# A change to a kernel

A Trainium2 kernel in Tile for eight cores. Each change is traced through the code before it is run; then its result is given, and at the end why.

## The inputs

From the reference program:

~~~python
kernel_name = 'mk_decoder_preln_d1_seqx_r8_8033e1'
~~~

The reference program's inputs, by name, type and shape, before any split over the cores:

~~~text
x: bfloat16 [8, 256, 128]
ctx_1024: bfloat16 [8, 1601, 128]
fside_BxS2_0: bfloat16 [8, 1601]
L0_attn_WQ_w: bfloat16 [128, 128]
L0_attn_WQ_b: bfloat16 [128]
L0_attn_WK_w: bfloat16 [128, 128]
L0_attn_WK_b: bfloat16 [128]
L0_attn_WV_w: bfloat16 [128, 128]
L0_attn_WV_b: bfloat16 [128]
L0_attn_Wo_w: bfloat16 [128, 128]
L0_attn_Wo_b: bfloat16 [128]
L0_xattn_wq: bfloat16 [128, 128]
L0_xattn_bq: bfloat16 [128]
L0_xattn_wk: bfloat16 [128, 128]
L0_xattn_bk: bfloat16 [128]
L0_xattn_wv: bfloat16 [128, 128]
L0_xattn_bv: bfloat16 [128]
L0_xattn_wo: bfloat16 [128, 128]
L0_xattn_bo: bfloat16 [128]
L0_ffn_gate_w: bfloat16 [8, 128]
L0_ffn_w_gate: bfloat16 [8, 128, 256]
L0_ffn_w_up: bfloat16 [8, 128, 256]
L0_ffn_w_down: bfloat16 [8, 256, 128]
~~~

## The kernel

This version passes the check below. Parts that the changes do not touch are left out, as marked.

~~~python
import numpy as np
import ml_dtypes
from concourse import mybir, bass
BF = mybir.dt.bfloat16
F16 = mybir.dt.float16
F32 = mybir.dt.float32
ENG = mybir.EngineType
ALU = mybir.AluOpType
ACT = mybir.ActivationFunctionType
SCALE = float(1.0 / np.sqrt(8.0))
SHIFT = 24.0
NEG = -60000.0
B8 = ("core_a", "core_b", "hbm")
def input_shard_spec():
    return {
        "x": (B8, None, None),
        "ctx_1024": (B8, None, None),
        "fside_BxS2_0": (B8, None),
    }
def _tables():
    d = np.arange(128)
    j = d % 8
# ... lines 23 to 40 left out
def kernel(tc, ins, outs):
    nc = tc.nc
    out = outs[0]
    V, S, T, G = nc.vector, nc.scalar, nc.tensor, nc.gpsimd
# ... lines 45 to 53 left out
    ):
        def big():
            return ps.tile([128, 1024], F32, name="big", tag="big", bufs=3)
        def small():
            return ps.tile([128, 512], F32, name="misc", tag="misc", bufs=1)
        def new_acc():
            return ps.tile([128, 512], F32, name="acc", tag="acc", bufs=1)
        ctxm = tc.manual_schedule(engines={ENG.PE, ENG.Activation, ENG.DVE, ENG.Pool, ENG.SP})
        ctxm.__enter__()
        def load(name, src, shape, eng=None, dt=BF):
            t = cp.tile(shape, dt, name=name)
            (eng or nc.sync).dma_start(out=t[:], in_=src)
            return t
        def row(n):
            return ins[n][:].rearrange("(o p) -> o p", o=1)
        def tl(name, shape, dt=F32):
            return cp.tile(shape, dt, name=name)
# ... lines 71 to 83 left out
        G.dma_start(out=vecA[0:1, :], in_=row("L0_attn_WQ_b"))
        G.dma_start(out=vecA[1:2, :], in_=row("L0_attn_WK_b"))
        WK = load("WK", ins["L0_attn_WK_w"][:, :], [128, 128])
        WQ = load("WQ", ins["L0_attn_WQ_w"][:, :], [128, 128])
# ... lines 88 to 90 left out
        WV = load("WV", ins["L0_attn_WV_w"][:, :], [128, 128])
# ... lines 92 to 98 left out
        IB = load("IB", dbf[:, :], [128, 128])
# ... lines 100 to 121 left out
        HIND, BM = tb[:, 896:912], tb[:, 912:928]
        COS, SIN, ROWM = cs[:, 0:256], cs[:, 256:512], cs[:, 512:516]
        def warm(n, cols=512, tag=big):
            p = tag()
            for _ in range(n):
                T.matmul(out=p[:, 0:cols], lhsT=zt[:, 0:128], rhs=zt[:, 0:cols], start=True, stop=True, skip_group_check=True)
        wz = new_acc()
        def dm(n, cols=128):
            for _ in range(n):
                T.matmul(out=wz[:, 0:cols], lhsT=zt[:, 0:128], rhs=zt[:, 0:cols], start=True, stop=True, skip_group_check=True)
# ... lines 132 to 136 left out
        KP = tl("KP", [128, 2, 128], BF)
        K13 = tl("K13", [128, 128], BF)
        VP = tl("VP", [128, 8, 2, 9], BF)
        def ln_stats(src, tag):
            mv = wp.tile([128, 2], F32, name="mv" + tag, tag="mv", bufs=3)
            r2 = wp.tile([128, 1], F32, name="r2" + tag, tag="r2", bufs=3)
            ln_into(mv, r2, src, tag)
            return mv, r2
        def ln_into(mv, r2, src, tag):
            st = wp.tile([128, 6], F32, name="st" + tag, tag="st")
            V.bn_stats(out=st[:], in_=src)
            V.bn_aggr(out=mv[:], in_=st[:])
            V.tensor_scalar(out=mv[:, 1:2], in0=mv[:, 1:2], scalar1=1e-5, scalar2=None, op0=ALU.add)
            G.tensor_tensor(out=r2[:], in0=mv[:, 1:2], in1=nhalf[:], op=ALU.pow)
        def ln_apply(src, mv, r2, tag):
            xn = wp.tile([128, 128], F16, name="xn" + tag, tag="xn")
            V.tensor_scalar(out=xn[:], in0=src, scalar1=mv[:, 0:1], scalar2=r2[:], op0=ALU.subtract, op1=ALU.mult)
            return xn
        def transpose_to(dst, src, eng=None):
            p = ps.tile([128, 128], F16, name="tp", tag="misc", bufs=1)
            T.transpose(out=p[:], in_=src, identity=I16)
            if eng is S:
                S.copy(out=dst, in_=p[:])
            else:
                V.tensor_copy(out=dst, in_=p[:])
        WT = tl("WT", [128, 640], BF)
# ... lines 163 to 168 left out
        T.matmul(out=wt[:, 0:256], lhsT=WK[:], rhs=tb[:, 0:256], start=True, stop=True)
# ... lines 170 to 172 left out
        T.matmul(out=wt2[:, 0:256], lhsT=WQ[:], rhs=tb[:, 0:256], start=True, stop=True)
        S.copy(out=WT[:, 256:512], in_=wt2[:, 0:256])
        m = small()
        T.matmul(out=m[:, 0:2], lhsT=vecA[0:2, :], rhs=I16[0:2, 0:2], start=True, stop=True)
        xn = [None, None]
        xn[0] = ln_apply(x_sb[:, 0, :], *ln[0], "a0")
        V.tensor_copy(out=bqk[:], in_=m[:, 0:2])
        prs = [None, None]
        def qkv_T(c):
            transpose_to(xnT[:, c * 128 : (c + 1) * 128], xn[c][:])
        def qkv_bias(c):
            pr = prs[c] = big()
            for i, (mat, b) in enumerate([(I16, 1), (I16, 0), (PERM, 1), (PERM, 0)]):
                o = (i // 2) * 512 + (i % 2) * 128
                T.matmul(out=pr[:, o : o + 128], lhsT=mat, rhs=bqk[:, b : b + 1].to_broadcast([128, 128]), start=i % 2 == 0, stop=False, skip_group_check=True)
        def qkv_proj(c):
            pr = prs[c]
            cc = slice(c * 128, (c + 1) * 128)
            for i, w in enumerate([0, 2, 1, 3]):
                o = (i // 2) * 512 + (i % 2) * 128
                T.matmul(out=pr[:, o : o + 128], lhsT=WT[:, w * 128 : (w + 1) * 128], rhs=xnT[:, cc], start=False, stop=True, skip_group_check=True)
        rope = tl("rope", [128, 2, 2, 128], F16)
        Qc = [tl(f"qc{c}", [128, 4, 128], F16) for c in range(2)]
        def qkv_rope(c):
            cc = slice(c * 128, (c + 1) * 128)
            pr = prs[c]
            ta = wp.tile([128, 2, 128], F32, name="ta")
            tb2 = wp.tile([128, 2, 128], F32, name="tb2")
            cb = COS[:, cc].unsqueeze(1).to_broadcast([128, 2, 128])
            sb = SIN[:, cc].unsqueeze(1).to_broadcast([128, 2, 128])
            V.tensor_tensor(out=ta[:], in0=pr[:, 0:256].rearrange("p (i q) -> p i q", i=2), in1=cb, op=ALU.mult)
            V.tensor_tensor(out=tb2[:], in0=pr[:, 512:768].rearrange("p (i q) -> p i q", i=2), in1=sb, op=ALU.mult)
            V.tensor_tensor(out=rope[:, c], in0=ta[:], in1=tb2[:], op=ALU.add)
            V.tensor_tensor(out=Qc[c][:], in0=rope[:, c, 1, :].unsqueeze(1).to_broadcast([128, 4, 128]), in1=HM3, op=ALU.mult)
        def qkv_v(c):
            vp = small()
            T.matmul(out=vp[:, 0:128], lhsT=xnT[:, c * 128 : (c + 1) * 128], rhs=WT[:, 512:640], start=True, stop=True)
            S.copy(out=vself[:, c, :, 0:8], in_=vp[:, 0:128].rearrange("p (h j) -> p h j", h=16))
        def s_mask(sc):
            for u in range(2):
                T.matmul(out=sc[:, u * 512 : (u + 1) * 512], lhsT=I16, rhs=MASK.unsqueeze(1).to_broadcast([128, 4, 128]), start=True, stop=False)
        def s_scores(sc, c, kt, half):
            for u in range(2):
                r = slice(64 * half + 32 * u, 64 * half + 32 * u + 32)
                T.matmul(out=sc[:, u * 512 : (u + 1) * 512], lhsT=rope[r, kt, 0, :], rhs=Qc[c][r].rearrange("p i q -> p (i q)"), start=kt != c, stop=True)
        def s_exp(sc):
            P = pp.tile([128, 1024], BF, name="P", tag="P")
            S.activation(P[:], sc[:], ACT.Exp, scale=SCALE)
            return P
        def s_av(acc, P, kt, half, first):
            for hh in range(8):
                h = half * 8 + hh
                T.matmul(out=acc[:, h * 10 : h * 10 + 10], lhsT=P[:, hh * 128 : (hh + 1) * 128], rhs=vself[:, kt, h, :], start=first and hh == 0, stop=True, skip_group_check=True)
        xb = tl("xb", [128, 2, 128])
        bo2 = tl("bo2", [128, 128])
# ... lines 228 to 230 left out
        xb2 = tl("xb2", [128, 2, 128])
        yc = [tl(f"y{c}", [128, 128], BF) for c in range(2)]
        every = [tl(f"every{c}", [64, 8, 2, 128], BF) for c in range(2)]
        def exchange(c):
            with tc.collective(replica_groups=[list(range(8))], shared_outs=[every[c][:]], sems=1) as cc:
                (recv,) = cc.sems
                cc.remote_dma_broadcast_einops(every[c][:], yc[c][:], remote_sem=recv, repeat="R (p t) f -> S p R t f", sizes={"t": 2})
                cc.wait_inc(recv, 16, acquire=[every[c][:]])
            nc.sync.dma_start(out=out[:, c * 128 : (c + 1) * 128, :].rearrange("r (p t) f -> p r (t f)", t=2), in_=every[c][:].rearrange("p r t f -> p r (t f)"))
        QX = [tl(f"qx{c}", [128, 4, 128], F16) for c in range(2)]
        okt = tl("okt", [128, 4, 2, 16], BF)
        def fin(acc, w, base, wT, dst, tag, k, at=None, spare=None):
            st = {"at": at}
            def f1():
                r = wp.tile([128, 16], F32, name="rc" + tag, tag="rc")
                a3 = acc[:, 0 : 16 * w].rearrange("p (h j) -> p h j", h=16)
                V.reciprocal(out=r[:], in_=a3[:, :, 8])
                at = st["at"] = wp.tile([128, 16, 8], F16, name="at" + tag, tag="at")
                V.tensor_tensor(out=at[:], in0=a3[:, :, 0:8], in1=r[:].unsqueeze(2).to_broadcast([128, 16, 8]), op=ALU.mult)
                G.tensor_scalar(out=okt[:, k, 0, :], in0=r[:], scalar1=1e-30, scalar2=1.0, op0=ALU.is_ge, op1=ALU.mult)
                G.tensor_scalar(out=okt[:, k, 1, :], in0=r[:], scalar1=1e30, scalar2=1.0, op0=ALU.is_le, op1=ALU.mult)
            def f2():
                st["aT"] = wp.tile([128, 128], F16, name="aT" + tag, tag="aT")
                transpose_to(st["aT"][:], st["at"][:].rearrange("p h j -> p (h j)"))
            def f3():
                o = spare() if spare else small()[:, 0:128]
                T.matmul(out=o, lhsT=st["aT"][:], rhs=wT, start=spare is None, stop=True, skip_group_check=True)
                V.tensor_tensor(out=dst, in0=base, in1=o, op=ALU.add)
            return [f1, f2, f3]
        def to_q(c):
            st = {}
            def q1():
                st["ln"] = ln_stats(x1[:, c, :], f"b{c}")
            def q2():
                st["xn"] = ln_apply(x1[:, c, :], *st["ln"], f"b{c}")
            def xb_():
                G.tensor_tensor(out=xb2[:, c, :], in0=x1[:, c, :], in1=bo2[:], op=ALU.add)
            def q3():
                st["xT"] = wp.tile([128, 128], F16, name="x1T", tag="x1T")
                transpose_to(st["xT"][:], st["xn"][:])
            def q4():
                q = small()
                T.matmul(out=q[:, 0:128], lhsT=wq[:], rhs=st["xT"][:], start=True, stop=True)
                V.scalar_tensor_tensor(out=QX[c][:], in0=q[:, 0:128].unsqueeze(1).to_broadcast([128, 4, 128]), scalar=colB[:, 2:3], in1=HM3, op0=ALU.add, op1=ALU.mult)
            return [q1, q2, q3, q4, xb_]
        ctxT = tl("ctxT", [128, 14, 128], BF)
        KTr = tl("KTr", [128, 14, 128], BF)
        KTM = tl("KTM", [128, 4, 1536], BF)
        VX = tl("VX", [128, 12, 16, 9], BF)
# ... lines 280 to 282 left out
        def kv(b, ev=None, tag="misc", tag3="misc"):
            cT = ctxT[:, b * 4 : b * 4 + 4, :].rearrange("p t k -> p (t k)")
            kr = KTr[:, b * 4 : b * 4 + 4, :].rearrange("p t k -> p (t k)")
            def k1():
                p = ps.tile([128, 4, 128], BF, name="ctp", tag=tag, bufs=1)
                for t in range(4):
                    T.transpose(out=p[:, t, :], in_=ctxn[:, b * 4 + t, :], identity=IB[:])
                V.tensor_copy(out=ctxT[:, b * 4 : b * 4 + 4, :], in_=p[:])
            def k2():
                p = ps.tile([128, 512], F32, name="kvp", tag=tag, bufs=1) if ev is None else big()[:, 0:512]
                T.matmul(out=p[:], lhsT=wk[:], rhs=cT, start=True, stop=True)
                if ev is S:
                    S.activation(kr, p[:], ACT.Identity, bias=colB[:, 1:2])
                else:
                    V.tensor_scalar(out=kr, in0=p[:], scalar1=colB[:, 1:2], scalar2=None, op0=ALU.add)
            def km(g, eng):
                def f():
                    o = KTM[:, g, b * 512 : (b + 1) * 512]
                    if eng is V:
                        V.tensor_scalar(out=o, in0=kr, scalar1=ROWM[:, g : g + 1], scalar2=None, op0=ALU.mult)
                    else:
                        G.tensor_scalar(out=o, in0=kr, scalar1=ROWM[:, g : g + 1], scalar2=1.0, op0=ALU.mult, op1=ALU.mult)
                return f
            def k3():
                p = ps.tile([128, 512], F32, name="kvp", tag=tag3, bufs=1)
                for t in range(4):
                    T.matmul(out=p[:, t * 128 : (t + 1) * 128], lhsT=ctxT[:, b * 4 + t, :], rhs=wv[:], start=True, stop=True, skip_group_check=True)
                V.tensor_tensor(
                    out=VX[:, b * 4 : b * 4 + 4, :, 0:8], in0=p[:].rearrange("p (t h j) -> p t h j", t=4, h=16),
                    in1=wf[:, b * 4 : b * 4 + 4].unsqueeze(2).unsqueeze(3).to_broadcast([128, 4, 16, 8]), op=ALU.mult,
                )
            return k1, k2, km, k3
        def kv_tail():
            st = {}
            def t1():
                p = ps.tile([128, 128], BF, name="ctp2", tag="misc", bufs=1)
                T.transpose(out=p[:, 0:65], in_=ctxn[0:65, 12, :], identity=IB[0:65, 0:65])
                V.tensor_copy(out=ctxT[:, 12, :].rearrange("p (s k) -> p s k", s=2), in_=p[:, 0:64].unsqueeze(1).to_broadcast([128, 2, 64]))
                V.tensor_copy(out=ctxT[:, 13, :], in_=p[:, 64:65].to_broadcast([128, 128]))
            def t2():
                p = small()
                T.matmul(out=p[:, 0:65], lhsT=wk[:], rhs=ctxT[:, 12:14, :].rearrange("p t k -> p (t k)")[:, 64:129], start=True, stop=True)
                V.tensor_scalar(out=KTr[:, 12, 0:65], in0=p[:, 0:65], scalar1=colB[:, 1:2], scalar2=None, op0=ALU.add)
                for pr_ in range(2):
                    for s_ in range(2):
                        g = pr_ + 2 * s_
                        G.tensor_copy(out=KP[32 * g : 32 * g + 32, pr_, 64 * s_ : 64 * s_ + 64], in_=KTr[32 * g : 32 * g + 32, 12, 0:64])
                V.tensor_scalar(out=K13[:, 0:16], in0=HIND, scalar1=KTr[:, 12, 64:65], scalar2=None, op0=ALU.mult)
            def t3():
                p = small()
                for t in (12, 13):
                    T.matmul(out=p[:, (t - 12) * 128 : (t - 11) * 128], lhsT=ctxT[:, t, :], rhs=wv[:], start=True, stop=True, skip_group_check=True)
                T.matmul(out=p[:, 256:264], lhsT=gw[:], rhs=I16[0:8, 0:8], start=True, stop=True, skip_group_check=True)
                p3 = p[:, 0:256].rearrange("p (t h j) -> p t h j", t=2, h=16)
                V.tensor_scalar(out=VP[0:64, :, 0, 0:8], in0=p3[0:64, 0, 0:8, :], scalar1=wf[0:64, 12:13], scalar2=None, op0=ALU.mult)
                V.tensor_scalar(out=VP[64:128, :, 1, 0:8], in0=p3[64:128, 0, 8:16, :], scalar1=wf[64:128, 12:13], scalar2=None, op0=ALU.mult)
                V.scalar_tensor_tensor(out=V13[:, :, 0:8], in0=p3[:, 1, :, :], scalar=wf[:, 13:14], in1=BM.unsqueeze(2).to_broadcast([128, 16, 8]), op0=ALU.mult, op1=ALU.mult)
                V.tensor_copy(out=gwT[:], in_=p[:, 256:264])
            return [t1, t2, t3]
# ... lines 342 to 345 left out
        def rope_a(c):
            cc = slice(c * 128, (c + 1) * 128)
            ta = wp.tile([128, 2, 128], F32, name="ta")
            V.tensor_tensor(out=ta[:], in0=prs[c][:, 0:256].rearrange("p (i q) -> p i q", i=2), in1=COS[:, cc].unsqueeze(1).to_broadcast([128, 2, 128]), op=ALU.mult)
            return ta
        def rope_b(c):
            cc = slice(c * 128, (c + 1) * 128)
            tb2 = wp.tile([128, 2, 128], F32, name="tb2")
            V.tensor_tensor(out=tb2[:], in0=prs[c][:, 512:768].rearrange("p (i q) -> p i q", i=2), in1=SIN[:, cc].unsqueeze(1).to_broadcast([128, 2, 128]), op=ALU.mult)
            return tb2
        def rope_c(c, ta, tb2):
            V.tensor_tensor(out=rope[:, c], in0=ta[:], in1=tb2[:], op=ALU.add)
        def rope_d(c):
            V.tensor_tensor(out=Qc[c][:], in0=rope[:, c, 1, :].unsqueeze(1).to_broadcast([128, 4, 128]), in1=HM3, op=ALU.mult)
        def vproj(c, eng):
            vp = small()
            T.matmul(out=vp[:, 0:128], lhsT=xnT[:, c * 128 : (c + 1) * 128], rhs=WT[:, 512:640], start=True, stop=True)
            eng(out=vself[:, c, :, 0:8], in_=vp[:, 0:128].rearrange("p (h j) -> p h j", h=16))
# ... lines 364 to 369 left out
        tb0 = rope_b(0)
        T.matmul(out=wt2[:, 0:128], lhsT=WV[:], rhs=I16, start=True, stop=True, skip_group_check=True)
        S.copy(out=WT[:, 512:640], in_=wt2[:, 0:128])
        xn[1] = ln_apply(x_sb[:, 1, :], *ln[1], "a1")
# ... lines 374 to 378 left out
        tp1 = ps.tile([128, 128], F16, name="tp", tag="misc", bufs=1)
        T.transpose(out=tp1[:], in_=xn[1][:], identity=I16)
        rope_c(0, ta0, tb0)
        V.tensor_copy(out=xnT[:, 128:256], in_=tp1[:])
# ... lines 383 to 388 left out
        kb0 = kv(0, S, "acc")
        m = small()
        T.matmul(out=m[:, 0:4], lhsT=vecB[0:4, :], rhs=I16[0:4, 0:4], start=True, stop=True)
        ta1 = rope_a(1)
        tb1 = rope_b(1)
        V.tensor_copy(out=colB[:], in_=m[:, 0:4])
        bvr = tl("bvr", [128, 2, 128], BF)
        G.tensor_tensor(out=bvr[:, 0, :], in0=ones[:], in1=colB[:, 0:1].to_broadcast([128, 128]), op=ALU.mult)
        rope_c(1, ta1, tb1)
        m = small()
        T.matmul(out=m[:, 0:128], lhsT=Wo[:], rhs=I16, start=True, stop=True)
        V.tensor_copy(out=WoT[:], in_=m[:, 0:128])
        rope_d(1)
        kb0[0]()
        bo1 = tl("bo1", [128, 128])
        m = small()
        T.matmul(out=m[:, 0:128], lhsT=ones[0:1, :], rhs=ro1[:], start=True, stop=False)
        T.matmul(out=m[:, 0:128], lhsT=bvr[:, 0, :], rhs=WoT[:], start=False, stop=True)
        V.tensor_copy(out=bo1[:], in_=m[:, 0:128])
        def dp(n):
            for _ in range(n):
                T.matmul(out=prs[1][:, 0:128], lhsT=zt[:, 0:128], rhs=zt[:, 0:128], start=True, stop=True, skip_group_check=True)
        G.tensor_tensor(out=xb[:], in0=x_sb[:], in1=bo1[:].unsqueeze(1).to_broadcast([128, 2, 128]), op=ALU.add)
        G.tensor_tensor(out=bvr[:, 1, :], in0=ones[:], in1=colB[:, 3:4].to_broadcast([128, 128]), op=ALU.mult)
        s1 = [(0, 0), (0, 1), (1, 0), (1, 1)]
        sc1 = [None] * 4
        P1 = [None] * 4
        def sc_alloc(i):
            sc1[i] = big()
            if s1[i][0] == 1:
                s_mask(sc1[i])
        def sc_emit(i):
            kt, h = s1[i]
            s_scores(sc1[i], 1, kt, h)
# ... lines 423 to 447 left out
        kb0[2](0, V)()
        V.tensor_scalar(out=wf[:], in0=wl[:], scalar1=1e-20, scalar2=None, op0=ALU.add)
        G.tensor_copy(out=VX[:, :, :, 8], in_=wf[:, 0:12].unsqueeze(2).to_broadcast([128, 12, 16]))
        q0[2]()
        sc_emit(3)
# ... lines 453 to 455 left out
        def busy(n):
            for _ in range(n):
                T.matmul(out=sc_pre[:, 0:128], lhsT=zt[:, 0:128], rhs=zt[:, 0:128], start=True, stop=True, skip_group_check=True)
        q0[3]()
        acc = new_acc()
# ... lines 461 to 474 left out
        def bo2_():
            m = small()
            T.matmul(out=m[:, 0:128], lhsT=ones[0:1, :], rhs=ro2[:], start=True, stop=False)
            T.matmul(out=m[:, 0:128], lhsT=bvr[:, 1, :], rhs=wo[:], start=False, stop=True)
            V.tensor_copy(out=bo2[:], in_=m[:, 0:128])
            q0[4]()
            G.tensor_copy(out=VP[0:64, :, 0, 8], in_=wf[0:64, 12:13].to_broadcast([64, 8]))
            G.tensor_copy(out=VP[64:128, :, 1, 8], in_=wf[64:128, 12:13].to_broadcast([64, 8]))
            V.tensor_scalar(out=V13[:, :, 8], in0=BM, scalar1=wf[:, 13:14], scalar2=None, op0=ALU.mult)
        accs = [None, None]
        a_first = [True, True]
        def grp_scores(c, lhs):
            q = QX[c][:].rearrange("p i q -> p (i q)")
            sc = big()
            for u in range(2):
                T.matmul(out=sc[:, u * 512 : (u + 1) * 512], lhsT=lhs[u], rhs=q, start=True, stop=True)
            return sc
        def item(c, kind, t=0, half=0):
            if kind == "g":
                lhs = [KTM[:, 2 * half + u, t * 128 : (t + 1) * 128] for u in range(2)]
            else:
                lhs = [KP[:, 0, :], KP[:, 1, :]]
            return (c, kind, t, half, lhs)
        def av(it, P):
# ... lines 499 to 502 left out
            if kind == "g":
                for hh in range(8):
                    h = half * 8 + hh
                    T.matmul(out=acc[:, h * 9 : h * 9 + 9], lhsT=P[:, hh * 128 : (hh + 1) * 128], rhs=VX[:, t, h, :], start=a_first[c], stop=True, skip_group_check=True)
                    a_first[c] = False
            else:
                a4 = acc[:, 0:144].rearrange("p (s h j) -> p h s j", s=2, h=8)
                for h in range(8):
                    T.matmul(out=a4[:, h, :, :], lhsT=P[:, h * 128 : (h + 1) * 128], rhs=VP[:, h, :, :], start=False, stop=True, skip_group_check=True)
        def odd(c):
            st = {}
            def f():
                st["sc"] = small()
                for k in range(4):
                    T.matmul(out=st["sc"][:, 0:128], lhsT=K13[:], rhs=QX[c][:, k, :], start=k == 0, stop=k == 3)
            def f2():
                st["P"] = wp.tile([128, 128], BF, name="P13", tag="P13")
                S.activation(st["P"][:], st["sc"][:, 0:128], ACT.Exp, scale=SCALE)
            def g():
                T.matmul(out=accs[c][:, 0:144], lhsT=st["P"][:], rhs=V13[:].rearrange("p h j -> p (h j)"), start=False, stop=True, skip_group_check=True)
            return [f, f2, g]
        def ffn_pieces(c, last):
            st = {}
            def prep1():
                st["ln"] = ln_stats(x2[:, c, :], f"c{c}")
            def again():
                ln_into(*st["ln"], x2[:, c, :], f"d{c}")
            def prep2():
                st["xn"] = ln_apply(x2[:, c, :], *st["ln"], f"c{c}")
            def prep3():
                xT = st["xT"] = wp.tile([128, 128], F16, name="x3T", tag="x3T")
                transpose_to(xT[:], st["xn"][:])
                st["hT"] = wp.tile([128, 16, 128], BF, name="hT", tag="hT")
                st["th"] = {}
                st["gu"] = {}
            def route1():
                p = small()[:, 0:8] if last else accs[1][:, 144:152]
                T.matmul(out=p, lhsT=st["xT"][:], rhs=gwT[:], start=last, stop=True, skip_group_check=True)
                lg = st["lg"] = wp.tile([128, 8], F32, name="lg", tag="lg")
                V.tensor_copy(out=lg[:], in_=p)
                m8 = st["m8"] = wp.tile([128, 8], F32, name="m8", tag="m8")
                V.max(out=m8[:], in_=lg[:])
                z = wp.tile([128, 8], F32, name="z", tag="z")
                V.tensor_scalar(out=z[:], in0=lg[:], scalar1=m8[:, 0:1], scalar2=None, op0=ALU.subtract)
                st["z"] = z
            def route1b():
                ex = st["ex"] = wp.tile([128, 8], F32, name="ex", tag="ex")
                S.activation(ex[:], st["z"][:], ACT.Exp)
            def route_t():
                t_ = st["t"] = wp.tile([128, 8], F32, name="tz", tag="tz")
                S.activation(t_[:], st["z"][:], ACT.Tanh, scale=0.5)
            def route_r():
                d = st["d"] = wp.tile([128, 8], F32, name="dz", tag="dz")
                V.tensor_scalar(out=d[:], in0=st["t"][:], scalar1=-1.0, scalar2=1.0, op0=ALU.mult, op1=ALU.add)
                V.reciprocal(out=st["d"][:], in_=st["d"][:])
            def route_x():
                ex = st["ex"] = wp.tile([128, 8], F32, name="ex", tag="ex")
                Z = st["Z"] = wp.tile([128, 1], F32, name="Z", tag="Z")
                V.scalar_tensor_tensor(out=ex[:], in0=st["t"][:], scalar=1.0, in1=st["d"][:], op0=ALU.add, op1=ALU.mult, accum_out=Z[:])
            def route_z():
                Z = st["Z"] = wp.tile([128, 1], F32, name="Z", tag="Z")
                V.reduce_sum(out=Z[:], in_=st["ex"][:], axis=mybir.AxisListType.X)
            def route_c():
                cw = st["cw"] = wp.tile([128, 8], F32, name="cw", tag="cw")
                sm = st["sm"] = wp.tile([128, 1], F32, name="sm", tag="sm")
                V.scalar_tensor_tensor(out=cw[:], in0=st["lg"][:], scalar=st["m8"][:, 1:2], in1=st["ex"][:], op0=ALU.is_ge, op1=ALU.mult, accum_out=sm[:])
            def route_e():
                V.scalar_tensor_tensor(out=st["sm"][:], in0=st["Z"][:], scalar=1e-20, in1=st["sm"][:], op0=ALU.mult, op1=ALU.add)
            def route_i():
                rs = st["rs"] = wp.tile([128, 1], F32, name="rs", tag="rs")
                V.reciprocal(out=rs[:], in_=st["sm"][:])
            def route_w():
                V.tensor_scalar(out=st["cw"][:], in0=st["cw"][:], scalar1=st["rs"][:], scalar2=1.0 if last else 0.5, op0=ALU.mult, op1=ALU.mult)
            def route2():
                for f in ((route_t, route_r, route_x) if last else (route_z,)) + (route_c, route_e, route_i, route_w):
                    f()
            def mm2(p):
                def f():
                    gu = st["gu"][p] = small()
                    for part, w in enumerate((wg, wu)):
                        for fh in range(2):
                            o = part * 256 + fh * 128
                            T.matmul(out=gu[:, o : o + 128], lhsT=w[:, p, fh::2], rhs=st["xT"][:], start=True, stop=True, skip_group_check=True)
                return f
            def act2(p):
                def f():
                    th = st["th"][p] = wp.tile([128, 256], F32, name="th2", tag="th2", bufs=2)
                    S.activation(th[:], st["gu"][p][:, 0:256], ACT.Tanh, scale=0.5)
                return f
            def mul2(p):
                def f():
                    th, gu = st["th"][p], st["gu"][p]
                    V.scalar_tensor_tensor(out=th[:], in0=th[:], scalar=1.0, in1=gu[:, 0:256], op0=ALU.add, op1=ALU.mult)
                    V.tensor_tensor(out=st["hT"][:, p * 2 : p * 2 + 2, :].rearrange("p k q -> p (k q)"), in0=th[:], in1=gu[:, 256:512], op=ALU.mult)
                return f
            def gmm(qd):
                def f():
                    if qd < 3:
                        t_ = big()
                        st["g", qd], st["u", qd] = t_[:, 0:512], t_[:, 512:1024]
                    else:
                        st["g", qd], st["u", qd] = new_acc()[:], small()[:]
                    for w, o_ in ((wg, st["g", qd]), (wu, st["u", qd])):
                        for k in range(4):
                            e, fh = (qd * 4 + k) // 2, k % 2
                            T.matmul(out=o_[:, k * 128 : (k + 1) * 128], lhsT=w[:, e, fh::2], rhs=st["xT"][:], start=True, stop=True, skip_group_check=True)
                return f
            def act(qd):
                def f():
                    if qd == 3:
                        ub = wp.tile([128, 512], BF, name="ub", tag="ub")
                        S.copy(out=ub[:], in_=st["u", qd])
                        st["u", qd] = ub[:]
                    th = st["th"][qd] = wp.tile([128, 512], BF if qd == 3 else F32, name="th", tag=f"th{qd}")
                    S.activation(th[:], st["g", qd], ACT.Silu)
                return f
            def mul(qd):
                def f():
                    V.tensor_tensor(
                        out=st["hT"][:, qd * 4 : qd * 4 + 4, :].rearrange("p k q -> p (k q)"), in0=st["th"][qd][:],
                        in1=st["u", qd], op=ALU.mult,
                    )
                return f
            def down(qd, tailq=False):
                def f():
                    if last and qd == 3:
                        yo = [new_acc()[:, 0:128], big()[:, 0:128]]
                    else:
                        y_ = st["y_", qd] = big() if tailq or last else small()
                        yo = [y_[:, 0:128], y_[:, 128:256]]
                    for e2 in range(2):
                        e = qd * 2 + e2
                        for fh in range(2):
                            T.matmul(out=yo[e2], lhsT=st["hT"][:, e * 2 + fh, :], rhs=wd[:, e, fh, :], start=fh == 0, stop=fh == 1, skip_group_check=True)
                    st["yo", qd] = yo
                return f
            def comb2(qd):
                def f():
                    y3 = st["y_", qd][:, 0:256].rearrange("p (e d) -> p e d", e=2)
                    cur = st.get("c2")
                    dst = wp.tile([128, 2, 128], F32, name="yt", tag="yt")
                    V.tensor_tensor(out=dst[:], in0=y3, in1=st["cw"][:, 2 * qd : 2 * qd + 2].unsqueeze(2).to_broadcast([128, 2, 128]), op=ALU.mult)
                    if qd == 0:
                        G.tensor_tensor(out=dst[:, 0, :], in0=dst[:, 0, :], in1=x2[:, c, :], op=ALU.add)
                    else:
                        G.tensor_tensor(out=dst[:], in0=dst[:], in1=cur[:], op=ALU.add)
                    st["c2"] = dst
                    if qd == 3:
                        G.tensor_tensor(out=yc[c][:], in0=dst[:, 0, :], in1=dst[:, 1, :], op=ALU.add)
                return f
            def comb(qd, only=(0, 1)):
                if not last:
                    return comb2(qd)
                def f():
                    yo = st["yo", qd]
                    for e2 in only:
                        e = qd * 2 + e2
                        cur = st.get("c", x2[:, c, :])
                        dst = wp.tile([128, 128], F32, name="ya", tag="ya0")[:]
                        V.scalar_tensor_tensor(out=dst, in0=yo[e2], scalar=st["cw"][:, e : e + 1], in1=cur, op0=ALU.mult, op1=ALU.add)
                        st["c"] = dst
                return f
            def scal(qd, only=(0, 1)):
                def f():
                    for e2 in only:
                        t_ = st["sc", qd * 2 + e2] = wp.tile([128, 128], BF, name="ys", tag="ys", bufs=6)
                        S.activation(t_[:], st["yo", qd][e2], ACT.Copy, scale=st["cw"][:, qd * 2 + e2 : qd * 2 + e2 + 1])
                return f
            def accu(es, first=False, end=False):
                def f():
                    if first:
                        st["ysum"] = small()
                    for i, e in enumerate(es):
                        T.matmul(out=st["ysum"][:, 0:128], lhsT=IB[:], rhs=st["sc", e][:], start=first and i == 0, stop=end and i == len(es) - 1)
                return f
            def fin_y():
                V.tensor_tensor(out=yc[c][:], in0=st["c"], in1=st["ysum"][:, 0:128], op=ALU.add)
            return dict(st=st, again=again, prep1=prep1, prep2=prep2, prep3=prep3, route1=route1, route1b=route1b, route2=route2, rt=dict(t=route_t, r=route_r, x=route_x, c=route_c, e=route_e, i=route_i, w=route_w), mm2=mm2, act2=act2, mul2=mul2, gmm=gmm, act=act, mul=mul, down=down, comb=comb, scal=scal, accu=accu, fin_y=fin_y)
        def seq(*fs_):
            def f():
                for g in fs_:
                    g()
            return f
        items = []
        hooks = {}
        for c in range(2):
            base = len(items)
            its = [item(c, "g", t, h) for t in range(12) for h in range(2)]
            its.insert(20, item(c, "p"))
            items += its
            o = odd(c)
            at_ = (13, 19)[c]
            hooks.setdefault(at_, []).append(o[0])
            hooks.setdefault(at_ + 3, []).append(o[1])
            hooks.setdefault((20, 33)[c], []).append(o[2])
        def hook(i, *f):
            hooks.setdefault(i, []).extend(f)
        scs = {}
        scs[0] = sc_pre
        scs[1] = sc_2
        scs[2] = grp_scores(0, items[2][4])
        q1 = to_q(1)
        kb1, kb2 = kv(1), kv(2)
        for i, kb in ((0, kb1), (6, kb2)):
            hook(i, kb[0])
            hook(i + 1, kb[1], kb[2](0, V), kb[2](1, V), kb[2](2, G), kb[2](3, G))
            hook(i + 3, kb[3])
        hook(2, f1[1])
        hook(4, f1[2], q1[0])
        hook(5, q1[1])
        for i, f in enumerate(kv_tail()):
            hook(10 + i, f)
        hook(16, q1[2])
        hook(17, q1[3])
        hook(18, bo2_, q1[4])
        n = len(items)
        B = n // 2
        F0 = ffn_pieces(0, False)
        def x0fin():
            x0 = fin(accs[0], 9, xb2[:, 0, :], wo[:], x2[:, 0, :], "x0", 2, spare=lambda: accs[1][:, 152:280])
            hook(B, x0[1])
            hook(B + 1, x0[2], F0["prep1"])
            hook(B + 2, F0["prep2"])
            x0[0]()
        hook(B - 1, x0fin)
        hook(B + 3, F0["prep3"])
        hook(B + 4, F0["route1"])
        hook(B + 6, F0["route1b"])
        hook(B + 7, F0["route2"])
        late = []
        b = B + 5
        for qd in range(4):
            for pp_ in range(2):
                p = 2 * qd + pp_
                hook(b, F0["mm2"](p))
                hook(b + 1, F0["act2"](p), F0["mul2"](p))
                b += 2
            if b < n - 2:
                hook(b, F0["down"](qd), F0["comb"](qd))
                b += 1
            else:
                late.append(qd)
        nxt = 3
        for i in range(n):
            it = items[i]
            P = pp.tile([128, 1024], BF, name="P", tag="P")
            S.activation(P[:], scs.pop(i)[:], ACT.Exp, scale=SCALE)
            while nxt < n and nxt <= i + (3 if i < B + 5 else 2):
                scs[nxt] = grp_scores(items[nxt][0], items[nxt][4])
                nxt += 1
# ... lines 753 to 757 left out
        def slow_path():
            sp = {}
            def t(name, shape, dt=F32):
                return wp.tile(shape, dt, name=name, tag=name, bufs=1)
# ... lines 762 to 765 left out
            V.tensor_copy(out=lw[64:65, 12:13], in_=lw[64:65, 13:14])
            p = small()
            T.matmul(out=p[0:14, 0:128], lhsT=lw[:], rhs=i32_[:], start=True, stop=True)
            lwT = t("zlwT", [14, 128])
            V.tensor_scalar(out=lwT[:], in0=p[0:14, 0:128], scalar1=1.0 / SCALE, scalar2=None, op0=ALU.mult)
            DW = t("zDW", [14, 14, 128])
            V.tensor_tensor(out=DW[:], in0=lwT[:].unsqueeze(1).to_broadcast([14, 14, 128]), in1=i32_[0:14, 0:14].unsqueeze(2).to_broadcast([14, 14, 128]), op=ALU.mult)
            DWf = DW[:].rearrange("p t k -> p (t k)")
            o32 = t("zo32", [14, 128])
            V.memset(o32[:], 1.0)
            KTf = KTr[:].rearrange("p t k -> p (t k)")
            def softmax(sc, n):
                mx = t("zmx", [128, 1])
                V.reduce_max(out=mx[:], in_=sc, axis=mybir.AxisListType.X)
                V.tensor_scalar(out=mx[:], in0=mx[:], scalar1=-SCALE, scalar2=None, op0=ALU.mult)
                P = t("zP", [128, 1664], F16)
                den = t("zden", [128, 1])
                S.activation(P[:, 0:n], sc, ACT.Exp, scale=SCALE, bias=mx[:], accum_out=den[:])
                V.reciprocal(out=den[:], in_=den[:])
                return P, den
            def pT(P, j, rows):
                pt = ps.tile([128, 128], F16, name="tp", tag="misc", bufs=1)
                T.transpose(out=pt[0:rows, :], in_=P[:, j * 128 : j * 128 + rows], identity=I16)
                q = t("zPT", [128, 128], F16)
                V.tensor_copy(out=q[0:rows, :], in_=pt[0:rows, :])
                return q
            for c in range(2):
                at = t("zat", [128, 16, 8], F16)
                with tc.For_i(0, 16, 1) as h:
                    qh = t("zqh", [128, 128], F16)
                    V.tensor_tensor(out=qh[:], in0=rope[:, c, 1, :], in1=HIND[:, bass.ds(h, 1)].to_broadcast([128, 128]), op=ALU.mult)
                    sc = big()
                    n = 128 * (c + 1)
                    T.matmul(out=sc[:, c * 128 : n], lhsT=MASK, rhs=I16, start=True, stop=False, skip_group_check=True)
                    for j in range(c + 1):
                        T.matmul(out=sc[:, j * 128 : (j + 1) * 128], lhsT=qh[:], rhs=rope[:, j, 0, :], start=False, stop=True, skip_group_check=True)
                    P, den = softmax(sc[:, 0:n], n)
                    o = new_acc()
                    for j in range(c + 1):
# ... lines 805 to 812 left out
                QU = t("zqu", [128, 128], F16)
                V.tensor_tensor(out=QU[:], in0=QX[c][:, 0, :], in1=QX[c][:, 1, :], op=ALU.add)
                for k in (2, 3):
                    V.tensor_tensor(out=QU[:], in0=QU[:], in1=QX[c][:, k, :], op=ALU.add)
                with tc.For_i(0, 16, 1) as h:
                    qh = t("zqh", [128, 128], F16)
                    V.tensor_tensor(out=qh[:], in0=QU[:], in1=HIND[:, bass.ds(h, 1)].to_broadcast([128, 128]), op=ALU.mult)
                    sl = t("zs", [128, 1792])
                    with tc.For_i(0, 7, 1) as j:
                        sc = small()
                        cols = bass.ds(j * 256, 256)
                        T.matmul(out=sc[:, 0:256], lhsT=qh[:], rhs=KTf[:, cols], start=True, stop=False)
                        T.matmul(out=sc[:, 0:256], lhsT=o32[:], rhs=DWf[:, cols], start=False, stop=True)
                        V.tensor_copy(out=sl[:, cols], in_=sc[:, 0:256])
                    P, den = softmax(sl[:, 0:1601], 1601)
                    o = t("zo", [128, 128])
                    V.memset(o[:], 0.0)
                    V.memset(P[:, 1601:1664], 0.0)
                    with tc.For_i(0, 13, 1) as j:
                        pt = ps.tile([128, 128], F16, name="tp", tag="misc", bufs=1)
# ... lines 833 to 836 left out
                        T.matmul(out=po[:, 0:128], lhsT=q[:], rhs=ctxn[:, bass.ds(j, 1), :].rearrange("p o d -> p (o d)"), start=True, stop=True)
                        V.tensor_tensor(out=o[:], in0=o[:], in1=po[:, 0:128], op=ALU.add)
                    g = t("zg", [128, 128], F16)
                    V.tensor_scalar(out=g[:], in0=o[:, 0:128], scalar1=den[:], scalar2=None, op0=ALU.mult)
                    gT = t("zgT", [128, 128], F16)
                    transpose_to(gT[:], g[:])
                    p = small()
                    T.matmul(out=p[:, 0:8], lhsT=gT[:], rhs=wv[:, bass.ds(h * 8, 8)], start=True, stop=True)
                    V.tensor_copy(out=at[:, bass.ds(h, 1), :].rearrange("p o j -> p (o j)"), in_=p[:, 0:8])
                for f in fin(None, 9, xb2[:, c, :], wo[:], x2[:, c, :], f"z{c}", 0, at)[1:]:
                    f()
            for c in range(2):
                yz = t("zyz", [128, 128])
                F = ffn_pieces(c, True)
                for k in ("prep1", "prep2", "prep3", "route1", "route2"):
                    F[k]()
                V.tensor_copy(out=yz[:], in_=x2[:, c, :])
                with tc.For_i(0, 8, 1) as e:
                    gu = big()
                    for fh in range(2):
                        for k, w in enumerate((wg, wu)):
                            T.matmul(out=gu[:, (2 * k + fh) * 128 : (2 * k + fh + 1) * 128], lhsT=w[:, bass.ds(e, 1), fh::2].rearrange("p o f -> p (o f)"), rhs=F["st"]["xT"][:], start=True, stop=True, skip_group_check=True)
                    th = t("zth", [128, 256])
                    S.activation(th[:], gu[:, 0:256], ACT.Silu)
                    hh = t("zhh", [128, 2, 128], BF)
                    V.tensor_tensor(out=hh[:].rearrange("p f q -> p (f q)"), in0=th[:], in1=gu[:, 256:512], op=ALU.mult)
                    po = small()
                    for fh in range(2):
                        T.matmul(out=po[:, 0:128], lhsT=hh[:, fh, :], rhs=wd[:, bass.ds(e, 1), fh, :].rearrange("p o d -> p (o d)"), start=fh == 0, stop=fh == 1)
                    V.scalar_tensor_tensor(out=yz[:], in0=po[:, 0:128], scalar=F["st"]["cw"][:, bass.ds(e, 1)], in1=yz[:], op0=ALU.mult, op1=ALU.add)
                G.tensor_copy(out=yc[c][:], in_=yz[:])
        xf = fin(accs[1], 9, xb2[:, 1, :], wo[:], x2[:, 1, :], "x1", 3)
        S.activation(tiny[:, 1:2], tiny[:, 0:1], ACT.Silu)
        F1 = ffn_pieces(1, True)
        xf[0]()
        for qd in late:
            F0["down"](qd, True)()
        warm(8, 128)
        xf[1]()
        warm(6, 128)
        xf[2]()
        pm = new_acc()
        T.matmul(out=pm[0:1, 0:128], lhsT=ones[:, 0:1], rhs=okt[:].rearrange("p k o h -> p (k o h)"), start=True, stop=True)
        F1["prep1"]()
        for qd in late:
            F0["comb"](qd)()
        warm(20, 128)
        F1["prep2"]()
        fl = tl("fl", [1, 2])
        fli = tl("fli", [1, 1], mybir.dt.int32)
        V.tensor_reduce(out=fl[:, 0:1], in_=pm[0:1, 0:128], axis=mybir.AxisListType.X, op=ALU.min)
        F1["prep3"]()
        V.tensor_scalar(out=fli[:], in0=fl[:, 0:1], scalar1=127.5, scalar2=None, op0=ALU.is_lt)
        warm(6, 128)
        gmm, act, mul, down, comb, scal, accu = (F1[k] for k in ("gmm", "act", "mul", "down", "comb", "scal", "accu"))
        rt = F1["rt"]
        F1["route1"]()
        gmm(0)()
        rt["t"]()
        rt["r"]()
        rt["x"]()
        act(0)()
        gmm(1)()
        act(1)()
        mul(0)()
        gmm(2)()
        act(2)()
        rt["c"]()
        rt["e"]()
        mul(1)()
        gmm(3)()
        act(3)()
        rt["i"]()
        mul(2)()
        rt["w"]()
        down(0)()
        down(1)()
        mul(3)()
        scal(0)()
        comb(1)()
        down(2)()
        scal(2)()
        down(3)()
        accu((0, 1, 4, 5), first=True)()
        scal(3, (0,))()
        comb(3, (1,))()
        accu((6,), end=True)()
        F1["fin_y"]()
        v = nc.values_load(fli[0:1, 0:1], engines=[ENG.PE, ENG.Activation, ENG.DVE, ENG.Pool, ENG.SP], min_val=0, max_val=1)
        with tc.If(v != 0, preferred_fallthrough_block=False):
            slow_path()
        exchange(0)
        exchange(1)
        ctxm.__exit__(None, None, None)
~~~

## The check

Each version is built for the chip and then run in the instruction-level simulator with its race detector on. The run must end, and the outputs must be finite and agree with the reference within bounds. A version can fail by a data race, a semaphore race, a deadlock, NaN or inf, wrong values, a read of memory that it has not written, or a refusal by the build. The simulator fills memory that was never written with NaN and refuses most reads of bytes that still belong to an earlier tile. Tile gives a tile its slot at its first write; tiles of one tag take their slots in the order in which the code first writes them, while other ready work may be reordered; a deadlock over slots is found when the kernel is built.

## Change 1, to the kernel above

~~~diff
--- before.py
+++ after.py
@@ -539,11 +539,11 @@
                 p = small()[:, 0:8] if last else accs[1][:, 144:152]
                 T.matmul(out=p, lhsT=st["xT"][:], rhs=gwT[:], start=last, stop=True, skip_group_check=True)
                 lg = st["lg"] = wp.tile([128, 8], F32, name="lg", tag="lg")
+                m8 = st["m8"] = wp.tile([128, 8], F32, name="m8", tag="m8")
+                V.max(out=m8[:], in_=p)
+                z = wp.tile([128, 8], F32, name="z", tag="z")
+                V.tensor_scalar(out=z[:], in0=p, scalar1=m8[:, 0:1], scalar2=None, op0=ALU.subtract)
                 V.tensor_copy(out=lg[:], in_=p)
-                m8 = st["m8"] = wp.tile([128, 8], F32, name="m8", tag="m8")
-                V.max(out=m8[:], in_=lg[:])
-                z = wp.tile([128, 8], F32, name="z", tag="z")
-                V.tensor_scalar(out=z[:], in0=lg[:], scalar1=m8[:, 0:1], scalar2=None, op0=ALU.subtract)
                 st["z"] = z
             def route1b():
                 ex = st["ex"] = wp.tile([128, 8], F32, name="ex", tag="ex")
@@ -576,6 +576,13 @@
             def route2():
                 for f in ((route_t, route_r, route_x) if last else (route_z,)) + (route_c, route_e, route_i, route_w):
                     f()
+            def route_p():
+                Zs = wp.tile([128, 1], F32, name="Zs", tag="Zs")
+                G.tensor_scalar(out=Zs[:], in0=st["Z"][:], scalar1=1e-20, scalar2=1.0, op0=ALU.mult, op1=ALU.mult)
+                st["Zs"] = Zs
+            def route_d():
+                G.tensor_tensor(out=st["sm"][:], in0=st["sm"][:], in1=st["Zs"][:], op=ALU.add)
+                G.tensor_tensor(out=st["cw"][:], in0=st["cw"][:], in1=st["sm"][:].to_broadcast([128, 8]), op=ALU.divide)
             def mm2(p):
                 def f():
                     gu = st["gu"][p] = small()
@@ -625,7 +632,10 @@
                 return f
             def down(qd, tailq=False):
                 def f():
-                    if last and qd == 3:
+                    if last and qd == 0:
+                        st["m"] = small()
+                        yo = [st["m"][:, 0:128], st["m"][:, 128:256]]
+                    elif last and qd == 3:
                         yo = [new_acc()[:, 0:128], big()[:, 0:128]]
                     else:
                         y_ = st["y_", qd] = big() if tailq or last else small()
@@ -671,13 +681,13 @@
             def accu(es, first=False, end=False):
                 def f():
                     if first:
-                        st["ysum"] = small()
+                        st["ysum"] = st["m"][:, 256:384]
                     for i, e in enumerate(es):
-                        T.matmul(out=st["ysum"][:, 0:128], lhsT=IB[:], rhs=st["sc", e][:], start=first and i == 0, stop=end and i == len(es) - 1)
+                        T.matmul(out=st["ysum"], lhsT=IB[:], rhs=st["sc", e][:], start=first and i == 0, stop=end and i == len(es) - 1, skip_group_check=True)
                 return f
             def fin_y():
-                V.tensor_tensor(out=yc[c][:], in0=st["c"], in1=st["ysum"][:, 0:128], op=ALU.add)
-            return dict(st=st, again=again, prep1=prep1, prep2=prep2, prep3=prep3, route1=route1, route1b=route1b, route2=route2, rt=dict(t=route_t, r=route_r, x=route_x, c=route_c, e=route_e, i=route_i, w=route_w), mm2=mm2, act2=act2, mul2=mul2, gmm=gmm, act=act, mul=mul, down=down, comb=comb, scal=scal, accu=accu, fin_y=fin_y)
+                V.tensor_tensor(out=yc[c][:], in0=st["c"], in1=st["ysum"], op=ALU.add)
+            return dict(st=st, again=again, prep1=prep1, prep2=prep2, prep3=prep3, route1=route1, route1b=route1b, route2=route2, rt=dict(t=route_t, r=route_r, x=route_x, c=route_c, e=route_e, i=route_i, w=route_w, p=route_p, d=route_d), mm2=mm2, act2=act2, mul2=mul2, gmm=gmm, act=act, mul=mul, down=down, comb=comb, scal=scal, accu=accu, fin_y=fin_y)
         def seq(*fs_):
             def f():
                 for g in fs_:
@@ -895,6 +905,7 @@
         rt["t"]()
         rt["r"]()
         rt["x"]()
+        rt["p"]()
         act(0)()
         gmm(1)()
         act(1)()
@@ -902,22 +913,21 @@
         gmm(2)()
         act(2)()
         rt["c"]()
-        rt["e"]()
+        rt["d"]()
         mul(1)()
         gmm(3)()
         act(3)()
-        rt["i"]()
         mul(2)()
-        rt["w"]()
         down(0)()
         down(1)()
         mul(3)()
         scal(0)()
         comb(1)()
         down(2)()
-        scal(2)()
+        scal(2, (0,))()
+        comb(2, (1,))()
         down(3)()
-        accu((0, 1, 4, 5), first=True)()
+        accu((0, 1, 4), first=True)()
         scal(3, (0,))()
         comb(3, (1,))()
         accu((6,), end=True)()
~~~

### Trace

1. The diff, in order:
 - `route1`: `V.max` and the `z` subtraction read PSUM `p` instead of SBUF `lg`; the copy to `lg` moves last. Tags `m8`, `z`, `lg`; `p` is tag `misc` (last) or `accs[1][:, 144:152]`.
 - New `route_p`, `route_d` on Pool: new tile `Zs`, in-place writes to `sm` and `cw`.
 - `down`: for `last and qd == 0`, a `small()` tile `st["m"]` replaces a `big()`; `yo` is columns 0:128 and 128:256.
 - `accu`, `fin_y`: `ysum` becomes `st["m"][:, 256:384]`, with `skip_group_check=True`.
 - The returned dict gains `p` and `d`.
 - Tail: `rt["p"]` added, `rt["d"]` replaces `e`, `i`, `w`; expert 5 moves from `scal`/`accu` to `comb(2, (1,))`.

2. `route1`. Writer of `p`: the `gwT` matmul just above. Readers in order: `V.max(out=m8[:], in_=p)`, `V.tensor_scalar(out=z[:], in0=p, scalar1=m8[:, 0:1], ...)`, `V.tensor_copy(out=lg[:], in_=p)`. Each has one PSUM tensor input; the pointer scalar `m8` is in SBUF. The Trainium skill allows VectorE to read PSUM and bars only a second PSUM tensor input. `m8` is written before `z` reads it, and `lg` before `route_c` reads it. The values are the same fp32 numbers.

3. For F0, `p` shares a bank with the running `accs[1]`. Could PE's following attention matmuls into that bank meet the three V reads? The three reads are emitted together, before any later matmul of the hook loop, and dependencies are tracked by bank, so PE waits on the last of them. The start flag for F0 is still `start=last`, that is False, so no bits change. The cost is time only.

4. `route_p`. `G.tensor_scalar(out=Zs[:], in0=st["Z"][:], scalar1=1e-20, scalar2=1.0, ...)` reads `Z`, written by `accum_out=Z[:]` in `route_x`. The tail calls `rt["x"]()` and then `rt["p"]()`, so `st["Z"]` exists and is written. Operands are SBUF [128, 1]; the form is that of the printed G `okt` instructions. `Zs` is a 4-byte-per-partition tile, with one writer and one reader.

5. `route_d`. It reads `sm` and `cw`, both written by `route_c` on V (`accum_out=sm[:]`, `out=cw[:]`), then Pool computes `sm + Zs` and `cw / sm`. `rt["c"]` precedes `rt["d"]`. The second Pool instruction reads `sm` from the first: each Q7 core owns the same 16 partitions in both, and the tracked dependency covers it anyway. Is `ALU.divide` legal there? All operands are SBUF fp32, Pool already runs `tensor_tensor` with `ALU.pow` and with a [128, 1] broadcast. The Trainium skill does not list Pool's ALU operations, so a small doubt about refusal remains.

6. Arithmetic. Formerly `sm = Z*1e-20 + sm`, `rs = 1/sm`, `cw = cw*rs*1.0` for `last`. Now `cw = cw/(sm + Z*1e-20)`. These match to rounding. `sm` includes the largest expert, where z = 0, t = 0, ex = 1, so `sm` is at least 1 and no division by zero occurs. F0 and the slow path call `route2`, which still lists `route_e`, `route_i`, `route_w`; `rs` has no other reader.

7. Who waits for `cw` now? `scal` reads it on ACT as a pointer scale; `comb` reads it on V as a pointer scalar. Both are emitted after `rt["d"]`, so each gets a wait on Pool in place of the removed wait on V. Pool's `route_d` needs only V's `route_c` and its own `Zs`. Nothing Pool waits for comes from `scal` or `comb`: no cycle.

8. The `misc` slot, bufs=1. Sequence in the tail: transposes in `xf[1]`, `xf[2]`'s `small()`, `prep3`'s `tp`, `route1`'s `p`, `gmm(3)`'s `st["u",3]`, then `st["m"]`. The first write of `m` is `down(0)`'s matmul, which waits for release of u3. u3's last reader is `S.copy(out=ub[:], in_=st["u", qd])` in `act(3)`; `mul(3)` reads `ub`, not PSUM. PE: gmm(3), then down(0). ACT: act(3) ahead of scal(0). So PE waits on ACT, which waits only on gmm(3), already issued. Does another `misc` allocation fall between `down(0)` and `fin_y`? The printed list has down(1), down(2) on `big`, down(3) on `acc` and `big`, and `accu` no longer allocates. None does; the slow path's `small()` comes after `fin_y`.

9. The `big` slots, three of two banks each. gmm(0), gmm(1), gmm(2) take three; down(1), down(2), down(3) take them again after mul(0), mul(1), mul(2). On V these come before mul(3) and comb(1), and none depends on the later downs. Formerly four downs used `big`; now three do, so pressure falls. `new_acc()` in down(3) waits for `act(3)`'s read of g3.

10. Bits in bank `m`. down(0) trip e2=0: fh=0 start clears the bank and overwrites 0:128, fh=1 adds. e2=1: start clears all bits of the bank, the finished data in 0:128 stays, 128:256 is built. Then `accu((0, 1, 4), first=True)`: e=0 start clears bits again and overwrites 256:384; e=1 and e=4 add. `accu((6,), end=True)` adds with start False. Does any matmul with start in this bank fall between the four? PE order after the first accu call is directly the second; down(3) came before both and uses other banks. The sum is therefore kept.

11. Same-bank engines in `m`. `scal(0)` on ACT reads 0:256 while `accu`'s first matmul writes 256:384. The first matmul needs `sc,0` only, so ACT could still be reading for e=1. Is that a PSUM collision? Both columns belong to one tile, and any same-bank pair of two engines within a tensor is serialized; `scal(0)` is emitted first, so PE waits for both ACT reads. `fin_y` on V reads after the last matmul by data dependence.

12. Bank of down(2). `y_[:, 0:128]` and `y_[:, 128:256]` share one 2 KiB bank; `scal(2, (0,))` reads the first on ACT, `comb(2, (1,))` the second on V, with no data link between them. The Trainium skill says that ACT and DVE reads of one bank and quadrant collide, even on disjoint columns. This is the sharpest new pairing, since down(3) deliberately uses two tiles. The tracker, however, serializes any same-bank pair of two engines, not only pairs with a write; V gets a wait on ACT's read. ACT's scal(2) needs only down(2) and `cw`, so the wait ends.

13. Coverage of experts. `accu`: 0, 1, 4, 6. `comb`: 2, 3 (qd 1), 5 (qd 2), 7 (qd 3), starting from `x2`. All eight appear once. `comb(2, (1,))` takes the `last` branch and uses `st["yo", 2]`, set in down(2). `ys` has bufs=6 and now four users. The `ya0` chain goes from three tiles to four with the same dst-then-cur overlap already present inside comb(1).

14. Names. `st["ysum"]` is now an AP used unsliced in `accu` and `fin_y`; `st["m"]` is set in down(0), before `accu`. The slow path and F0 never reach the `last and qd == 0` branch, since the former does not call `down` and the latter has `last` False.

15. Weighing. No fault was found. The riskiest access is the unlinked ACT and DVE read of down(2)'s bank, closed by bank-level serialization within the tile; next is Pool's `ALU.divide`, for which `ALU.pow` on the same instruction is the nearest support. The shared bank `m` keeps its sum because `accu`'s start comes after both down(0) groups finish. The forecast is a pass.

Verdict before the run: it passes the check (chance of passing: 85 in 100).

### Result

The version was refused by the build.

~~~text
AssertionError: tensor_tensor on nc.gpsimd: divide with in0 dt.float32, in1 dt.float32 and out dt.float32 has no Pool-engine datapath: with a floating-point out the Pool engine runs only pow, or add, subtract and mult on floating-point inputs (neuron-cc: NCC_IBIR766 "the Pool engine only supports pow/add/subtract/mult for float TensorTensor", or NCC_IXCG966 / NCC_IXCG083 when in0 is a 32- or 64-bit integer); use nc.vector.tensor_tensor
~~~

## Trying a fix

Step 5 of the trace raised this fault as its small doubt: the message refuses `ALU.divide` in the second line of `route_d`, a Pool `tensor_tensor` on `cw` and `sm`. With float output a Pool `tensor_tensor` runs only pow, add, subtract and mult, so the quotient, if kept on Pool, needs those operations.

~~~diff
--- before.py
+++ after.py
@@ -583,5 +583,7 @@
             def route_d():
                 G.tensor_tensor(out=st["sm"][:], in0=st["sm"][:], in1=st["Zs"][:], op=ALU.add)
-                G.tensor_tensor(out=st["cw"][:], in0=st["cw"][:], in1=st["sm"][:].to_broadcast([128, 8]), op=ALU.divide)
+                G.tensor_tensor(out=st["sm"][:], in0=st["sm"][:], in1=nhalf[:], op=ALU.pow)
+                for _ in range(2):
+                    G.tensor_tensor(out=st["cw"][:], in0=st["cw"][:], in1=st["sm"][:].to_broadcast([128, 8]), op=ALU.mult)
             def mm2(p):
                 def f():
~~~

`nhalf` likely holds -0.5, as its use in `ln_into` implies. The power then gives the inverse root of a positive `sm` of about 1 or more, and two multiplications of `cw` by it equal the division to rounding. Only pow, add and mult remain on Pool, in forms printed elsewhere. There are two more Pool instructions and no new tile. A second fault hidden by the refusal, in the shared bank `m` or the tail order, is the main risk. Chance of passing: 87 in 100.

The patched version passed the check.

The run confirms that pow and mult on Pool are accepted and that the outputs agree within bounds, though the patched version was not run on a chip. It supports the reading of `nhalf` as -0.5, which rests on a left-out line. The patch cures the fault for the check and keeps `route_d` on Pool. It gives up the single division for a power and two multiplications. The still defined `route_i`, on V, was another place to form the inverse.

## Why change 1 failed

The rule comes from the message: a Pool `tensor_tensor` with floating-point output accepts a short list of operations, and division is not on it. Before the change no such division existed: `route_i` took the reciprocal on V and `route_w` multiplied there. The refusal falls when `rt["d"]()` creates the instruction, so neither schedule nor values matter.

On a chip. The build refuses this version, so no program exists and nothing reaches a chip.

The trace in hindsight. Step 5 went wrong. It quoted the right operation and asked "Is `ALU.divide` legal there?", then rested on Pool already running `tensor_tensor` with `ALU.pow`. That one operation is accepted does not show that another is. Step 15 repeated the inference by calling `ALU.pow` "the nearest support".

The printed code gave a warning, though no proof. Every printed Pool `tensor_tensor` of the passing kernel uses add, mult or pow. Its printed reciprocals run on V, as in `route_i`, and its divisions are reciprocal followed by multiply, as in `fin` and, with the `den` that `softmax` returns, in `slow_path`. The diff brings in the only printed `ALU.divide`, on a different engine from the code it replaces. That should have lowered the chance well below 85.

In steps 8 to 13 nothing printed contradicts the accounts of the `misc` slot, the bits in bank `m`, the experts, or the ACT and V reads of `down(2)`'s bank; the patched version leaves those parts as the change made them, and it passed. Step 3's "no bits change" is too strong: a matmul without start clears no bits, but it sets those of the columns it writes. The diff leaves that matmul as it was, so nothing turns on it.

To carry over. When a change moves float arithmetic from the Vector engine to a Pool `tensor_tensor`, check each ALU operation by name against what Pool accepts: pow, add, subtract and mult, by this message. A neighbouring operation that builds there is no evidence for a new one.
